# A change to a kernel

A Trainium2 kernel in raw Bass. Each change is traced through the code before it is run; then its result is given, and at the end why.

## The inputs

From the reference program:

~~~python
kernel_name = 'mk_prb_d1_jaxref_r8_287ab4'
~~~

The reference program's inputs, by name, type and shape:

~~~text
L0_attn_x: float32 [1, 2048, 128]
L0_attn_Wqkv: float32 [384, 128]
L0_attn_Wout: float32 [128, 128]
L0_attn_bout: float32 [128]
L0_ffn_wqkv: float32 [2, 128, 1536]
L0_ffn_q_scale: float32 [2, 64]
L0_ffn_k_scale: float32 [2, 64]
L0_ffn_wo: float32 [2, 512, 128]
L0_ffn_ln_g: float32 [2, 128]
L0_ffn_ln_b: float32 [2, 128]
L0_ffn_w1: float32 [2, 128, 682]
L0_ffn_b1: float32 [2, 682]
L0_ffn_w2: float32 [2, 341, 128]
L0_ffn_b2: float32 [2, 128]
~~~

## The kernel

This version passes the check below. Parts that the changes do not touch are left out, as marked.

~~~python
from contextlib import ExitStack
import numpy as np
import concourse.bass as bass
import concourse.mybir as mybir
from concourse.alu_op_type import AluOpType as ALU
F32 = mybir.dt.float32
BF16 = mybir.dt.bfloat16
ACT = mybir.ActivationFunctionType
AX = mybir.AxisListType
P = 128
N = 2048
DIM = 128
TILES = N // P
LAYERS = 2
HEADS, DH = 8, 64
HALF = DH // 2
INNER = HEADS * DH
WINDOW = 64
# ... lines 19 to 23 left out
WIDE = 512
SPANS = N // WIDE
MASKED = -1e30
PATCH, SHIFT = 20, 2
BLOCK = PATCH * SHIFT
PATCH_BLOCKS = 13
PATCHED = PATCH_BLOCKS * BLOCK
A_HEADS, A_DH = 16, 8
A_SCALE = A_DH ** -0.5
A_STEP = 2 * BLOCK
A_STEPS = -(-PATCHED // A_STEP)
# ... lines 35 to 39 left out
def constants():
# ... lines 41 to 45 left out
    scale = base[None, :] ** ((t.astype(np.float64)[:, None] - N // 2) / (WINDOW // 2))
    cos, sin = np.cos(freqs), np.sin(freqs)
    def table(parts):
        full = np.stack([np.concatenate(x, 1) for x in parts], 1).astype(np.float32)
        return np.ascontiguousarray(full.reshape(TILES, P, 2, DH).transpose(1, 0, 2, 3))
    qs, ks = scale * QK_SCALE, 1.0 / scale
    cos_t = table([(cos * qs, cos * qs), (cos * ks, cos * ks)])
    sin_t = table([(sin * qs, -sin * qs), (sin * ks, -sin * ks)])
    ident = np.eye(P, dtype=np.float32)
# ... lines 55 to 59 left out
    center = ident - 1.0 / P
    mean = np.full((P, P), 1.0 / P, np.float32)
    head_of = (np.arange(P)[:, None] % 32) // A_DH == np.arange(4)[None, :]
    key_head = np.arange(4 * PATCH) // PATCH
    value_head = (np.arange(P) % 32) // A_DH
    value_mask = np.zeros((P, P), np.float32)
    value_mask[:4 * PATCH] = key_head[:, None] == value_head[None, :]
    small = np.concatenate([ident, center, mean, value_mask, head_of], 1).astype(np.float32)
    masks = np.concatenate([ident, mask.reshape(P, -1)], 1).astype(np.float32)
    return {"cos_t": cos_t, "sin_t": sin_t, "small": small, "masks": masks}
def pack_vectors(ffn_b1, ffn_ln_g, ffn_ln_b, ffn_b2, attn_bout):
    b1 = np.zeros((LAYERS, 2, 3 * P), np.float32)
    b1[:, :, :HID] = np.reshape(ffn_b1, (LAYERS, 2, HID))
    rows = [b1.reshape(12, P), ffn_ln_g, ffn_ln_b, ffn_b2, np.reshape(attn_bout, (1, P))]
    return np.concatenate([np.asarray(r) for r in rows], 0).T
def after(eng, sem, count):
    if not isinstance(count, int) or count > 0:
        eng.wait_ge(sem, count)
def over_tiles(eng, step):
    for t in range(-2, 4):
        step(t, t % 2)
    with eng.Fori(2, TILES // 2 - 1) as i:
        step(i * 2, 0)
# ... lines 83 to 97 stand in the diff
          cos_d, sin_d, small_d, masks_d, out):
    ctx = ExitStack()
    with ctx:
        def sb(name, shape, dt=F32):
            return ctx.enter_context(nc.sbuf_tensor(name, shape, dt))
        def sem(name):
            return ctx.enter_context(nc.semaphore(name))
        small = sb("small", [P, 4 * P + 4])
        ident, center_w, mean_w = small[:, 0:P], small[:, P:2 * P], small[:, 2 * P:3 * P]
        value_mask, head_mask = small[:, 3 * P:4 * P], small[:, 4 * P:4 * P + 4]
        masks = sb("masks", [P, P + 2 * WIDE], BF16)
        ident_bf, usual_mask, first_mask = masks[:, 0:P], masks[:, P:P + WIDE], masks[:, P + WIDE:]
        cos_raw = sb("cos_raw", [P, TILES, 2, DH])
        sin_raw = sb("sin_raw", [P, TILES, 2, DH])
        cos_w = sb("cos_w", [P, TILES, 2, DH])
        sin_w = sb("sin_w", [P, TILES, 2, DH])
        qk_scale = sb("qk_scale", [P, LAYERS, 2, DH])
        a_wqkv_s = sb("a_wqkv_s", [P, 3 * DIM])
        a_wout_s = sb("a_wout_s", [P, DIM])
        wqkv_s = sb("wqkv_s", [P, LAYERS, 3 * INNER])
        wo_s = sb("wo_s", [P, LAYERS, CHUNKS, DIM])
        w1_s = sb("w1_s", [P, LAYERS, 2 * HID])
        w2_s = sb("w2_s", [P, LAYERS, 3, DIM])
        vectors = sb("vectors", [P, 19])
        b1_s = vectors[:, 0:12].rearrange("p (l a c) -> p l a c", l=LAYERS, a=2)
        vec_s = vectors[:, 12:19]
        b2_out = sb("b2_out", [P, 1])
        eps_s = sb("eps_s", [P, 2])
        x_raw = sb("x_raw", [P, TILES, DIM])
        xn_tok = sb("xn_tok", [P, TILES, DIM])
        stats = sb("stats", [P, TILES, 6])
        mv = sb("mv", [P, TILES, 2])
        ln0 = sb("ln0", [P, TILES])
        rstd0 = sb("rstd0", [P, TILES])
        xin = sb("xin", [P, 1 + N])
        x1 = sb("x1", [P, N])
        masks_f = x1[:, 0:P + 2 * WIDE]
        x1_shift = sb("x1_shift", [P, 1 + N])
        x_patch = sb("x_patch", [P, N])
        hn = xn_tok[:].rearrange("p t d -> p (t d)")
        stage = [sb(f"stage{i}", [P, P]) for i in range(2)]
# ... lines 139 to 149 left out
        v_off = [sb(f"v_off{i}", [P, INNER]) for i in range(2)]
# ... lines 151 to 156 left out
        o_t = sb("o_t", [P, INNER])
        def halves(tensor):
            return [tensor[:, 0:WIDE], tensor[:, WIDE:2 * WIDE]]
        ln_sq, ln_log, ln_rstd = halves(sq), halves(qkn), halves(rot1)
        gelu_s = halves(rot2)
        hh = probs[:].rearrange("p a k -> p (a k)").rearrange("p (a k) -> p a k", k=WIDE)
        hh = [hh[:, 0, :], hh[:, 1, :], probs_n[:, 0:4, :].rearrange("p a k -> p (a k)")]
        sum_t = probs_n[:, 4:8, :].rearrange("p a k -> p (a k)")
        out_s = o_t
        a_x = sb("a_x", [P, A_WIN])
        a_rep = sb("a_rep", [P, 4, 4, PATCH])
        a_q = sb("a_q", [P, A_WIN])
        a_k = sb("a_k", [P, 4, A_WIN])
        a_v = sb("a_v", [4 * PATCH, 4, DIM])
        a_max = sb("a_max", [P, A_HEADS])
        a_dif = sb("a_dif", [P, A_HEADS, PATCH])
        a_p = sb("a_p", [P, A_HEADS, PATCH])
        a_sum = sb("a_sum", [P, A_HEADS])
        a_inv = sb("a_inv", [P, A_HEADS])
        a_pn = sb("a_pn", [P, A_HEADS, PATCH])
        a_pt = sb("a_pt", [4 * PATCH, WIDE])
        a_o = sb("a_o", [P, DIM])
        ps = ctx.enter_context(nc.psum_tensor("ps", [P, 8 * WIDE], F32))
        def bank(b, n=1):
            return ps[:, b * WIDE:(b + n) * WIDE]
        qk_ps = bank(0, 2)
        v_ps = bank(2)
        s_ps = [bank(3), bank(4)]
        ot_ps = bank(5)
# ... lines 186 to 204 stand in the diff
        w_in = sem("w_in")
        fw_in = sem("fw_in")
        zeroed = sem("zeroed")
        stat_done = sem("stat_done")
        mv_done = sem("mv_done")
        ln0_done = sem("ln0_done")
        rstd0_done = sem("rstd0_done")
        xn_done = sem("xn_done")
        xn_tr = sem("xn_tr")
        xin0_done = sem("xin0_done")
# ... lines 215 to 222 left out
        a_dif_done = sem("a_dif_done")
# ... lines 224 to 226 left out
        a_pn_done = sem("a_pn_done")
        a_tp_done = sem("a_tp_done")
        a_pt_done = sem("a_pt_done")
        a_op_done = sem("a_op_done")
# ... lines 231 to 238 stand in the diff
        v_ready = sem("v_ready")
        sq_done = sem("sq_done")
        ss_done = sem("ss_done")
        lnss_done = sem("lnss_done")
        rnorm_done = sem("rnorm_done")
        qkn_done = sem("qkn_done")
        rot_done = sem("rot_done")
# ... lines 246 to 260 left out
        x1_shifted = sem("x1_shifted")
# ... lines 262 to 273 left out
        x2_done = sem("x2_done")
        tr_ready = sem("tr_ready")
        out_done = sem("out_done")
        stored = sem("stored")
# ... lines 278 to 287 stand in the diff
                sp.dma_start(qk_scale[:, :, part, :], scale.partition_broadcast(P)).then_inc(tab_in, 16)
            sp.dma_start(wqkv_s[:], wqkv.rearrange("l p n -> p l n")).then_inc(w_in, 16)
            sp.dma_start(wo_s[:], wo.rearrange("l (c p) n -> p l c n", p=P)).then_inc(w_in, 16)
            sp.dma_start(w1_s[:], w1.rearrange("l p n -> p l n")).then_inc(fw_in, 16)
            sp.dma_start(a_wout_s[:], a_wout_t).then_inc(fw_in, 16)
            for c, (at, size) in enumerate(HID_PARTS):
                sp.dma_start(w2_s[0:size, :, c, :],
                             w2[:, at:at + size, :].rearrange("l p n -> p l n")).then_inc(fw_in, 16)
            sp.dma_start(vectors[:], vectors_d).then_inc(fw_in, 16)
            def shift_values(n, parity):
# ... lines 298 to 304 stand in the diff
                        shift_values(t + layer * TILES, parity)
                over_tiles(sp, step)
            for j in range(SPANS):
                sp.wait_ge(out_done, j + 1)
                sp.dma_start(out[0, cols(j * WIDE, WIDE), :].rearrange("(q p) d -> p q d", p=P),
                             out_s[:].rearrange("p (q d) -> p q d", q=4)).then_inc(stored, 16)
            sp.wait_ge(stored, 16 * SPANS)
        @block.gpsimd
        def _(pool):
            pool.memset(xin[:, 0:1], 0.0).then_inc(zeroed, 1)
            pool.memset(x1_shift[:, 0:1], 0.0).then_inc(zeroed, 1)
            pool.memset(v_tok[1][:], 0.0).then_inc(zeroed, 1)
            pool.memset(k_t[0][:], 0.0).then_inc(zeroed, 1)
# ... lines 318 to 323 stand in the diff
                pool.tensor_copy(stage[parity][0:64, :], xin[0:64, cols(t * P + 1, P)]).then_inc(staged, 1)
                pool.tensor_copy(stage[parity][64:P, :], xin[64:P, cols(t * P, P)]).then_inc(staged, 1)
            def normalize(n, g, ended):
                after(pool, staged, ended)
                after(pool, x1_shifted, 2 * n - 4)
                after(pool, inv_done, 2 * n + (g + 1))
                after(pool, pt_ready, 2 * n + (g - 1))
                pool.tensor_tensor(probs_n[:, 4 * g:4 * g + 4, :], probs[:, 4 * g:4 * g + 4, :],
                                   row_inv[:, 4 * g:4 * g + 4].unsqueeze(2).broadcast_to([P, 4, P]),
                                   ALU.mult).then_inc(probs_n_done, 1)
            def shift_x1(n, t, ended):
                after(pool, probs_n_done, ended)
                after(pool, x1_done, n + 1)
# ... lines 337 to 349 stand in the diff
                        for g in range(2):
                            normalize(n, g, 2 * n + 6 if there(t + 2) else 2 * (n0 + TILES))
                    if there(t - 2):
# ... lines 353 to 370 stand in the diff
                    mm = pe.transpose(a_tp[0:4 * PATCH, g * P:(g + 1) * P],
                                      a_pn[:, 4 * g:4 * g + 4, :].rearrange("p h k -> p (h k)"), ident)
                mm.then_inc(a_tp_done, 1)
            def patch_scores(t):
                for j in range(4):
                    at = BLOCK * (j // 2) + j % 2
                    for g in range(QUADS):
                        mm = pe.matmul(a_s[32 * j:32 * j + 32, g, :],
# ... lines 379 to 381 left out
                mm.then_inc(a_s_done, 1)
            def weigh_patch_values(t):
                after(pe, a_pt_done, t + 1)
                after(pe, a_v_done, t + 1)
                after(pe, a_out_done, t)
                for j in range(4):
                    for g in range(QUADS):
                        mm = pe.matmul(a_op[32 * j:32 * j + 32, 32 * g:32 * g + 32],
                                       a_pt[:, g * P + 32 * j:g * P + 32 * j + 32],
                                       a_v[:, j, 32 * g:32 * g + 32], start=True, stop=True)
                mm.then_inc(a_op_done, 1)
            def project_patch_qk(t):
# ... lines 394 to 396 left out
                pe.matmul(a_q_ps, a_wqkv_s[:, 0:DIM], a_x[:], start=True, stop=True)
                pe.matmul(a_k_ps, a_wqkv_s[:, DIM:2 * DIM], a_x[:],
                          start=True, stop=True).then_inc(a_qk_done, 1)
            def project_patch_values(t):
                after(pe, a_v_done, t)
                for j in range(4):
                    mm = pe.matmul(a_vr[0:4 * PATCH, j * DIM:(j + 1) * DIM],
                                   a_rep[:, j, :, :].rearrange("p r i -> p (r i)"),
                                   a_wqkv_s[:, 2 * DIM:3 * DIM], start=True, stop=True)
                mm.then_inc(a_vr_done, 1)
            def patch_step(t):
                if there(t, A_STEPS):
                    after(pe, a_q_done, t + 1)
                    after(pe, a_k_done, t + 1)
                    after(pe, a_dif_done, t)
                if there(t - 1, A_STEPS):
                    turn_patch_probs(t - 1)
                if there(t, A_STEPS):
                    patch_scores(t)
                if there(t - 1, A_STEPS):
                    weigh_patch_values(t - 1)
                if there(t + 1, A_STEPS):
                    project_patch_qk(t + 1)
                    project_patch_values(t + 1)
# ... lines 421 to 438 stand in the diff
                              start=True, stop=True).then_inc(v_ready, 1)
                def turn(n):
                    after(pe, rot_done, 3 * n + 3)
                    after(pe, qkt_evac, 4 * n)
                    for part in range(2):
                        for c in range(CHUNKS):
                            at = part * INNER + c * P
                            pe.matmul(turn_ps[:, at:at + P], rot1[:, at:at + P], ident,
                                      start=True, stop=False, is_transpose=True)
                            mm = pe.matmul(turn_ps[:, at:at + P], rot2[:, at:at + P], ident,
                                           start=False, stop=True, is_transpose=True)
                        mm.then_inc(qkt_ready, 1)
                def scores(n, parity, g, mask):
# ... lines 452 to 454 left out
                    for cw in range(4):
                        c, w = 2 * g + cw // 2, cw % 2
                        mm = pe.matmul(s_ps[g][:, cw * P:(cw + 1) * P], q_diag[:, c, w, :],
                                       k_t[parity][:, c, w * WINDOW:w * WINDOW + P],
                                       start=False, stop=True, skip_group_check=True)
                    mm.then_inc(s_ready, 1)
                def turn_probs(n, g):
                    after(pe, probs_n_done, 2 * n + (g + 1))
                    for cw in range(4):
                        mm = pe.transpose(s_ps[g][:, cw * P:(cw + 1) * P], probs_n[:, 4 * g + cw, :], ident)
                    mm.then_inc(pt_ready, 1)
                def weigh_values(n, parity):
# ... lines 467 to 469 left out
                    for c in range(CHUNKS):
                        for w in range(2):
                            v = (v_off if w == 0 else v_tok)[parity]
                            for h in range(2):
                                head = (2 * c + h) * DH
                                mm = pe.matmul(ot_ps[64 * h:64 * h + 64, c * P + w * WINDOW:c * P + (w + 1) * WINDOW],
                                               v[:, head:head + DH],
                                               probs_t[:, 2 * c + w, h * WINDOW:(h + 1) * WINDOW],
                                               start=True, stop=True)
                    mm.then_inc(ot_ready, 1)
                def project_out(n):
                    after(pe, ot_evac, n + 1)
                    for c in range(CHUNKS):
                        mm = pe.matmul(y_ps[:, 0:P], wo_s[:, layer, c, :], o_t[:, c * P:(c + 1) * P],
                                       start=(c == 0), stop=(c == CHUNKS - 1))
                    mm.then_inc(y_ready, 1)
                def step(t, parity):
                    n = t + layer * TILES
                    if there(t):
# ... lines 489 to 496 stand in the diff
                        turn(n + 1)
                    if there(t):
                        turn_probs(n, 0)
                        turn_probs(n, 1)
                    if there(t + 1):
                        project_v(n + 1, 1 - parity)
                    if there(t - 1):
                        project_out(n - 1)
                over_tiles(pe, step)
                pe.wait_ge(x1_shifted, 2 * TILES * (layer + 1))
                def centered(j):
                    jj = SPANS * layer + j
                    after(pe, hn_scaled, jj - 1)
                    pe.matmul(cen_ps[j % 2], center_w, x1_shift[:, j * WIDE:(j + 1) * WIDE],
                              start=True, stop=True).then_inc(cen_ready, 1)
                centered(0)
                for j in range(SPANS):
                    jj = SPANS * layer + j
                    if j + 1 < SPANS:
                        centered(j + 1)
                    after(pe, ln_sq_done, jj + 1)
                    after(pe, ln_log_done, jj - 1)
                    pe.matmul(var_ps[j % 2], mean_w, ln_sq[j % 2], start=True, stop=True).then_inc(var_ready, 1)
                if layer == 0:
# ... lines 521 to 528 stand in the diff
                        pe.matmul(gate_ps[c % 2][0:size, :], w1_s[:, layer, HID + at:HID + at + size],
# ... lines 530 to 535 stand in the diff
                    for c, (at, size) in enumerate(HID_PARTS):
                        after(pe, hh_done, 3 * jj + (c + 1))
# ... lines 538 to 560 stand in the diff
                    after(act, a_op_done, t - 1)
                    act.copy(a_pt[:], a_tp[0:4 * PATCH, :]).then_inc(a_pt_done, 1)
                if there(t, A_STEPS):
                    after(act, a_dif_done, t + 1)
                    act.activation(a_p[:], a_dif[:], ACT.Exp).then_inc(a_p_done, 1)
                if there(t + 1, A_STEPS):
# ... lines 567 to 576 stand in the diff
                def inverse_norms(n):
                    after(act, ss_done, 2 * n + 2)
                    act.activation(lnss[:], ssc[:], ACT.Ln, scale=LN_SHIFT).then_inc(lnss_done, 1)
                    after(act, lnss_done, n + 1)
                    act.activation(rnorm[:], lnss[:], ACT.Exp, scale=-0.5, bias=eps_s[:, 1:2]).then_inc(rnorm_done, 1)
                def take_v(n, parity):
                    after(act, v_ready, n + 1)
                    after(act, v_off_in, 32 * n)
                    act.copy(v_tok[parity][:], v_ps).then_inc(v_evac, 1)
                def take_q(n):
                    after(act, qkt_ready, 2 * n + 1)
                    for h in range(2):
                        rows = slice(64 * h, 64 * h + 64)
                        act.copy(q_diag[rows, :, :, 64 * h:64 * h + 64].rearrange("p c w q -> p (c w) q"),
                                 turn_ps[rows, 0:INNER].rearrange("p (cw q) -> p cw q", q=WINDOW)
                                 ).then_inc(qkt_evac, 1)
                def take_k(n, parity, layers_last):
                    after(act, qkt_ready, 2 * n + 2)
                    k_new = turn_ps[:, INNER:].rearrange("p (c k) -> p c k", c=CHUNKS)
                    act.copy(k_t[parity][:, :, WINDOW:], k_new).then_inc(qkt_evac, 1)
                    if layers_last:
                        act.memzero(k_t[1 - parity][:, :, 0:WINDOW]).then_inc(qkt_evac, 1)
                    else:
                        act.copy(k_t[1 - parity][:, :, 0:WINDOW], k_new[:, :, WINDOW:]).then_inc(qkt_evac, 1)
                def exps(n, g):
                    after(act, max_done, 2 * n + (g + 1))
                    after(act, probs_n_done, 2 * n + (g - 1))
                    for cw in range(4):
                        k = 4 * g + cw
                        e = act.activation(probs[:, k, :], s_ps[g][:, cw * P:(cw + 1) * P], ACT.Exp,
                                           bias=neg_max[:, k:k + 1], accum_out=row_sum[:, k:k + 1])
                    e.then_inc(probs_done, 1)
                def take_o(n):
                    after(act, ot_ready, n + 1)
                    after(act, y_ready, n)
                    act.copy(o_t[:], ot_ps).then_inc(ot_evac, 1)
                def step(t, parity):
                    n = t + layer * TILES
# ... lines 615 to 621 stand in the diff
                    if there(t + 1):
                        take_q(n + 1)
                        take_k(n + 1, 1 - parity, isinstance(t, int) and t + 2 == TILES)
                    if there(t + 2):
                        inverse_norms(n + 2)
                    if there(t + 1):
                        take_v(n + 1, 1 - parity)
                over_tiles(act, step)
                def variance(j):
                    jj = SPANS * layer + j
                    after(act, cen_ready, jj + 1)
                    act.activation(ln_sq[j % 2], cen_ps[j % 2], ACT.Square).then_inc(ln_sq_done, 1)
                variance(0)
                for j in range(SPANS):
                    jj = SPANS * layer + j
                    if j + 1 < SPANS:
                        variance(j + 1)
                    after(act, var_ready, jj + 1)
                    act.activation(ln_log[j % 2], var_ps[j % 2], ACT.Ln, bias=eps_s[:, 0:1]).then_inc(ln_log_done, 1)
                    after(act, ln_log_done, jj + 1)
                    after(act, hn_scaled, jj - 1)
                    act.activation(ln_rstd[j % 2], ln_log[j % 2], ACT.Exp, scale=-0.5).then_inc(ln_rstd_done, 1)
# ... lines 644 to 671 stand in the diff
                after(dve, a_staged, 3 * t + 1)
                for s in range(SHIFT):
                    of = a_x[:, 0:A_STEP].rearrange("p (b i s) -> p b i s", b=2, s=SHIFT)[:, :, :, s]
                    dve.tensor_copy(a_rep[:].rearrange("p (b s) r i -> p b s r i", s=SHIFT)[:, :, s],
                                    of.unsqueeze(2).broadcast_to([P, 2, 4, PATCH])).then_inc(a_staged, 1)
            def patch_keys(t):
                after(dve, a_qk_done, t + 1)
                after(dve, a_s_done, t)
                dve.tensor_tensor(a_k[:], a_k_ps.unsqueeze(1).broadcast_to([P, 4, A_WIN]),
                                  head_mask.unsqueeze(2).broadcast_to([P, 4, A_WIN]),
                                  ALU.mult).then_inc(a_k_done, 1)
            def patch_values(t):
                after(dve, a_vr_done, t + 1)
                after(dve, a_op_done, t)
                dve.tensor_tensor(a_v[:], a_vr[0:4 * PATCH, :].rearrange("p (j d) -> p j d", j=4),
                                  value_mask[0:4 * PATCH, :].unsqueeze(1).broadcast_to([4 * PATCH, 4, DIM]),
                                  ALU.mult).then_inc(a_v_done, 1)
            def patch_differences(t):
# ... lines 690 to 694 left out
                dve.tensor_tensor(a_dif[:].rearrange("p (g h) k -> p g h k", g=4), s4,
                                  a_max[:].rearrange("p (g h) -> p g h", g=4).unsqueeze(3)
                                  .broadcast_to([P, 4, 4, PATCH]), ALU.subtract).then_inc(a_dif_done, 1)
            def patch_step(t):
                if there(t + 1, A_STEPS):
                    stage_patches(t + 1)
                if there(t, A_STEPS):
# ... lines 702 to 706 left out
                if there(t - 1, A_STEPS):
                    after(dve, a_op_done, t)
                    dve.tensor_copy(a_o[:], a_op[:, 0:DIM]).then_inc(a_o_done, 1)
                if not there(t, A_STEPS) and there(t + 1, A_STEPS):
                    patch_keys(0)
                if there(t, A_STEPS):
                    patch_values(t)
                    if there(t + 1, A_STEPS):
                        patch_keys(t + 1)
                    after(dve, a_inv_done, t + 1)
                    after(dve, a_tp_done, t)
                    dve.tensor_tensor(a_pn[:], a_p[:], a_inv[:].unsqueeze(2).broadcast_to([P, A_HEADS, PATCH]),
# ... lines 719 to 741 stand in the diff
                    after(dve, ss_done, 2 * n + 1)
                    dve.tensor_scalar(ssc[:], ss[:], NORM_FLOOR_SQ, None, ALU.max).then_inc(ss_done, 1)
                def unit(n):
                    after(dve, rnorm_done, n + 1)
                    after(dve, rot_done, 3 * n)
                    dve.tensor_tensor(qkn[:].rearrange("p (h d) -> p h d", d=DH),
                                      qk_ps.rearrange("p (h d) -> p h d", d=DH),
                                      rnorm[:].unsqueeze(2).broadcast_to([P, 2 * HEADS, DH]),
                                      ALU.mult).then_inc(qkn_done, 1)
                def rotate_cos(n, t):
                    cos = cos_w[:, cols(t, 1), :, :].rearrange("p a b d -> p (a b) d")
                    dve.tensor_tensor(rot1[:].rearrange("p (a h d) -> p a h d", a=2, d=DH),
                                      qkn[:].rearrange("p (a h d) -> p a h d", a=2, d=DH),
                                      cos.unsqueeze(2).broadcast_to([P, 2, HEADS, DH]),
                                      ALU.mult).then_inc(rot_done, 1)
                def rotate_sin(n, t, half):
                    after(dve, qkn_done, n + 1)
                    after(dve, qkt_ready, 2 * n)
                    of, to = half * HALF, (1 - half) * HALF
                    sin = sin_w[:, cols(t, 1), :, of:of + HALF].rearrange("p a b d -> p (a b) d")
                    dve.tensor_tensor(rot2[:].rearrange("p (a h d) -> p a h d", a=2, d=DH)[:, :, :, to:to + HALF],
                                      qkn[:].rearrange("p (a h d) -> p a h d", a=2, d=DH)[:, :, :, of:of + HALF],
                                      sin.unsqueeze(2).broadcast_to([P, 2, HEADS, HALF]),
                                      ALU.mult).then_inc(rot_done, 1)
# ... lines 766 to 775 left out
                                    s_ps[g].rearrange("p (c k) -> p c k", c=4)).then_inc(pt_evac, 1)
                def residual(n, t):
                    after(dve, y_ready, n + 1)
                    dve.tensor_tensor(x1[:, cols(t * P, P)], y_ps[:, 0:P], xin[:, cols(t * P + 1, P)],
# ... lines 780 to 785 stand in the diff
                        rotate_sin(n + 1, t + 1, 0)
                    if there(t):
                        maxima(n, 1)
                    if there(t + 1):
                        rotate_sin(n + 1, t + 1, 1)
                        rotate_cos(n + 1, t + 1)
# ... lines 792 to 798 stand in the diff
                        take_probs(n, 1)
                    if there(t + 2):
                        unit(n + 2)
                    if there(t - 1):
                        residual(n - 1, t - 1)
                over_tiles(dve, step)
                if layer == 0:
                    dve.wait_ge(fw_in, 16 * 6)
                for j in range(SPANS):
                    jj = SPANS * layer + j
                    span = slice(j * WIDE, (j + 1) * WIDE)
                    after(dve, ln_rstd_done, jj + 1)
                    dve.tensor_tensor(hn[:, span], cen_ps[j % 2], ln_rstd[j % 2], ALU.mult).then_inc(hn_scaled, 1)
                    after(dve, hn_scaled, jj + 1)
# ... lines 813 to 821 stand in the diff
                        after(dve, lin_ready, 3 * jj + (c + 1))
                        after(dve, ffn_ready, jj)
# ... lines 824 to 829 stand in the diff
                                                 vec_s[:, 4 + layer:5 + layer], x1[:, cols(j * WIDE, WIDE)],
                                                 ALU.add, ALU.add).then_inc(x2_done, 1)
# ... lines 832 to 842 stand in the diff
    named = {
        "x": inputs["L0_attn_x"],
        "a_wqkv_t": np.transpose(inputs["L0_attn_Wqkv"]),
        "a_wout_t": np.transpose(inputs["L0_attn_Wout"]),
# ... lines 847 to 862 left out
    out = nc.dram_tensor("out", (1, N, DIM), F32, kind="ExternalOutput").ap()
# ... lines 864 to 866 left out
~~~

## The check

Each version is built for the chip and then run in the instruction-level simulator with its race detector on. The run must end, and the outputs must be finite and agree with the reference within bounds. A version can fail by a data race, a semaphore race, a deadlock, NaN or inf, wrong values, a read of memory that it has not written, or a refusal by the build. The simulator fills memory that was never written with NaN and refuses most reads of bytes that still belong to an earlier tile.

## Change 1, to the kernel above

~~~diff
--- before.py
+++ after.py
@@ -83,15 +83,24 @@
         step(i * 2 + 1, 1)
     for t in range(TILES - 2, TILES + 1):
         step(t, t % 2)
+def is_at(t, value):
+    return isinstance(t, int) and t == value
 def there(t, count=TILES):
     return not isinstance(t, int) or 0 <= t < count
-def over_patches(eng, step):
+def over_patches(eng, step, in_front=lambda t: None):
     for t in range(-1, 2):
+        in_front(t)
         step(t)
     with eng.Fori(2, A_STEPS - 1) as t:
         step(t)
     for t in range(A_STEPS - 1, A_STEPS + 1):
+        in_front(t)
         step(t)
+def over_spans(eng, span):
+    span(0)
+    with eng.Fori(1, SPANS - 1) as j:
+        span(j)
+    span(SPANS - 1)
 def cols(start, size):
     return slice(start, start + size) if isinstance(start, int) else bass.ds(start, size)
 def build(nc, x, a_wqkv_t, a_wout_t, wqkv, q_scale, k_scale, wo, w1, w2, vectors_d,
@@ -186,19 +195,20 @@
         y_ps = ot_ps
         turn_ps = bank(6, 2)
         cen_ps = [bank(0), bank(1)]
-        var_ps = [bank(2), bank(3)]
-        gate_ps = [bank(0), bank(1)]
-        lin_ps = [bank(2), bank(3)]
-        ffn_ps = bank(4)
-        tr_ps = bank(5)
+        var_ps = [bank(2), bank(5)]
+        gate_ps = [bank(6), bank(7)]
+        lin_ps = [bank(3), bank(4)]
+        ffn_ps = bank(5)
+        tr_ps = bank(2)
         a_s = bank(0, 4).rearrange("p (g c) -> p g c", g=4)[:, :, 0:4 * PATCH]
         a_q_ps = bank(4)[:, 0:A_WIN]
         a_k_ps = bank(5)[:, 0:A_WIN]
         a_vr = bank(6)
         a_tp = bank(4)
         a_op = bank(7)
-        t0_ps = [bank(0), bank(1)]
-        x_in = sem("x_in")
+        t0_ps = bank(7)
+        x_in = [sem(f"x_in{g}") for g in range(SPANS)]
+        masks_in = sem("masks_in")
         const_in = sem("const_in")
         aw_in = sem("aw_in")
         tab_in = sem("tab_in")
@@ -231,8 +241,9 @@
         a_o_done = sem("a_o_done")
         a_ot_done = sem("a_ot_done")
         a_out_done = sem("a_out_done")
-        patch_done = sem("patch_done")
+        patch_rest_done = sem("patch_rest_done")
         tables_done = sem("tables_done")
+        b2_done = sem("b2_done")
         masks_done = sem("masks_done")
         staged = sem("staged")
         qk_ready = sem("qk_ready")
@@ -278,10 +289,10 @@
         block = ctx.enter_context(nc.Block())
         @block.sync
         def _(sp):
-            sp.dma_start(x_raw[:], x.rearrange("a (t p) d -> p (a t) d", p=P)).then_inc(x_in, 16)
-            sp.dma_start(small[:], small_d).then_inc(const_in, 16)
-            sp.dma_start(masks_f, masks_d).then_inc(const_in, 16)
-            sp.dma_start(a_wqkv_s[:], a_wqkv_t).then_inc(aw_in, 16)
+            for g in range(SPANS):
+                sp.dma_start(x_raw[:, 4 * g:4 * g + 4, :],
+                             x[0, g * WIDE:(g + 1) * WIDE, :].rearrange("(t p) d -> p t d", p=P)).then_inc(x_in[g], 16)
+            sp.dma_start(masks_f, masks_d).then_inc(masks_in, 16)
             sp.dma_start(cos_raw[:], cos_d).then_inc(tab_in, 16)
             sp.dma_start(sin_raw[:], sin_d).then_inc(tab_in, 16)
             for part, scale in enumerate((q_scale, k_scale)):
@@ -298,7 +309,7 @@
                 after(sp, v_evac, n + 1)
                 sp.dma_start(v_off[parity][0:WINDOW, :], v_tok[1 - parity][WINDOW:P, :]).then_inc(v_off_in, 16)
                 sp.dma_start(v_off[parity][WINDOW:P, :], v_tok[parity][0:WINDOW, :]).then_inc(v_off_in, 16)
-            sp.wait_ge(zeroed, 5)
+            sp.wait_ge(zeroed, 7)
             for layer in range(LAYERS):
                 def step(t, parity):
                     if there(t):
@@ -318,6 +329,23 @@
             pool.memset(eps_s[:, 0:1], LN_EPS).then_inc(zeroed, 1)
             pool.memset(eps_s[:, 1:2], LN_UNSHIFT).then_inc(zeroed, 1)
             pool.memset(q_diag[:], 0.0).then_inc(zeroed, 1)
+            for g in range(1, SPANS):
+                pool.wait_ge(rstd0_done, g + 1)
+                for t in range(4 * g, 4 * g + 4):
+                    pool.tensor_scalar(xn_tok[:, t, :], x_raw[:, t, :], mv[:, t, 0:1], rstd0[:, t:t + 1],
+                                       ALU.subtract, ALU.mult).then_inc(xn_done, 1)
+            pool.wait_ge(masks_in, 16)
+            pool.tensor_copy(masks[:], masks_f).then_inc(masks_done, 1)
+            def scale_tables(layer):
+                for raw, table in ((cos_raw, cos_w), (sin_raw, sin_w)):
+                    for part in range(2):
+                        pool.tensor_tensor(table[:, :, part, :], raw[:, :, part, :],
+                                           qk_scale[:, layer, part, :].unsqueeze(1).broadcast_to([P, TILES, DH]),
+                                           ALU.mult).then_inc(tables_done, 1)
+            pool.wait_ge(tab_in, 64)
+            scale_tables(0)
+            pool.wait_ge(xin0_done, SPANS)
+            pool.tensor_copy(x_patch[:, PATCHED:N], xin[:, 1 + PATCHED:1 + N]).then_inc(patch_rest_done, 1)
             def make_stage(n, t, parity):
                 after(pool, probs_n_done, 2 * n - 4)
                 after(pool, v_ready, n - 1)
@@ -337,13 +365,16 @@
                 pool.tensor_copy(x1_shift[0:64, cols(t * P, P)], x1[0:64, cols(t * P, P)]).then_inc(x1_shifted, 1)
                 pool.tensor_copy(x1_shift[64:P, cols(t * P + 1, P)], x1[64:P, cols(t * P, P)]).then_inc(x1_shifted, 1)
             for layer in range(LAYERS):
-                if layer == 0:
-                    pool.wait_ge(xin0_done, SPANS)
-                else:
-                    pool.wait_ge(x2_done, SPANS)
                 n0 = layer * TILES
                 def step(t, parity):
                     n = t + n0
+                    if is_at(t, -2):
+                        pool.wait_ge(tables_done, 4 * (layer + 1))
+                        pool.wait_ge(patch_rest_done, 1)
+                    if layer > 0 and is_at(t, -2):
+                        pool.wait_ge(x2_done, SPANS * (layer - 1) + 1)
+                    if layer > 0 and is_at(t, 0):
+                        pool.wait_ge(x2_done, SPANS * layer)
                     if there(t + 2):
                         make_stage(n + 2, t + 2, parity)
                     if there(t):
@@ -353,18 +384,25 @@
                         shift_x1(n - 2, t - 2, 2 * n + 2 if there(t) else 2 * n)
                 over_tiles(pool, step)
                 shift_x1(n0 + TILES - 1, TILES - 1, 2 * (n0 + TILES))
+                if layer < LAYERS - 1:
+                    pool.wait_ge(x1_shifted, 2 * (n0 + TILES))
+                    pool.wait_ge(rot_done, 3 * TILES * (layer + 1))
+                    scale_tables(layer + 1)
         @block.tensor
         def _(pe):
-            pe.wait_ge(const_in, 32)
-            for g in range(SPANS):
+            def turn_input(g):
                 pe.wait_ge(xn_done, 4 * g + 4)
-                if g >= 2:
-                    pe.wait_ge(xin0_done, g - 1)
+                after(pe, xin0_done, g)
                 for q in range(4):
-                    mm = pe.transpose(t0_ps[g % 2][:, q * P:(q + 1) * P], xn_tok[:, 4 * g + q, :], ident)
+                    mm = pe.transpose(t0_ps[:, q * P:(q + 1) * P], xn_tok[:, 4 * g + q, :], ident)
                 mm.then_inc(xn_tr, 1)
-            pe.wait_ge(aw_in, 16)
-            pe.wait_ge(xin0_done, SPANS)
+            def project_qk(layer, n, parity):
+                after(pe, staged, 2 * n + 2)
+                after(pe, qkn_done, n)
+                pe.matmul(qk_ps[:, 0:INNER], stage[parity][:], wqkv_s[:, layer, 0:INNER],
+                          start=True, stop=True)
+                pe.matmul(qk_ps[:, INNER:], stage[parity][:], wqkv_s[:, layer, INNER:2 * INNER],
+                          start=True, stop=True).then_inc(qk_ready, 1)
             def turn_patch_probs(t):
                 after(pe, a_pn_done, t + 1)
                 for g in range(QUADS):
@@ -421,18 +459,25 @@
                 if there(t - 1, A_STEPS):
                     after(pe, a_o_done, t)
                     pe.transpose(a_op[:, P:2 * P], a_o[:], ident).then_inc(a_ot_done, 1)
-            over_patches(pe, patch_step)
+            def in_front(t):
+                if t == -1:
+                    pe.wait_ge(const_in, 16)
+                    turn_input(0)
+                    pe.wait_ge(aw_in, 16)
+                if t == 0:
+                    turn_input(1)
+                if t == 1:
+                    turn_input(2)
+                    turn_input(3)
+                    pe.wait_ge(xin0_done, SPANS)
+                if t == A_STEPS:
+                    pe.wait_ge(w_in, 32)
+                    pe.wait_ge(a_dif_done, A_STEPS)
+                    project_qk(0, 0, 0)
+            over_patches(pe, patch_step, in_front)
             pe.wait_ge(a_out_done, A_STEPS)
-            pe.wait_ge(w_in, 32)
             pe.wait_ge(masks_done, 1)
             for layer in range(LAYERS):
-                def project_qk(n, parity):
-                    after(pe, staged, 2 * n + 2)
-                    after(pe, qkn_done, n)
-                    pe.matmul(qk_ps[:, 0:INNER], stage[parity][:], wqkv_s[:, layer, 0:INNER],
-                              start=True, stop=True)
-                    pe.matmul(qk_ps[:, INNER:], stage[parity][:], wqkv_s[:, layer, INNER:2 * INNER],
-                              start=True, stop=True).then_inc(qk_ready, 1)
                 def project_v(n, parity):
                     after(pe, v_evac, n)
                     pe.matmul(v_ps, stage[parity][:], wqkv_s[:, layer, 2 * INNER:],
@@ -489,8 +534,8 @@
                         mask = first_mask if isinstance(t, int) and t == 0 else usual_mask
                         scores(n, parity, 0, mask)
                         scores(n, parity, 1, mask)
-                    if there(t + 2):
-                        project_qk(n + 2, parity)
+                    if there(t + 2) and not is_at(t, -2):
+                        project_qk(layer, n + 2, parity)
                     if there(t - 1):
                         weigh_values(n - 1, 1 - parity)
                     if there(t + 1):
@@ -521,8 +566,14 @@
                     pe.wait_ge(fw_in, 16 * 6)
                 pe.wait_ge(hn_done, SPANS * (layer + 1))
                 if layer == LAYERS - 1:
-                    pe.wait_ge(patch_done, 1)
-                with pe.Fori(0, SPANS) as j:
+                    pe.wait_ge(patch_rest_done, 1)
+                def turn_out(j):
+                    after(pe, x2_done, SPANS * layer + j + 1)
+                    after(pe, out_done, j)
+                    for q in range(4):
+                        mm = pe.transpose(tr_ps[:, q * P:(q + 1) * P], sum_t[:, q * P:(q + 1) * P], ident)
+                    mm.then_inc(tr_ready, 1)
+                def span(j):
                     jj = j + SPANS * layer
                     for c, (at, size) in enumerate(HID_PARTS):
                         after(pe, hh_done, 3 * jj if c < 2 else 3 * jj + 1)
@@ -530,6 +581,10 @@
                                   hn[:, cols(j * WIDE, WIDE)], start=True, stop=True).then_inc(gate_ready, 1)
                         pe.matmul(lin_ps[c % 2][0:size, :], w1_s[:, layer, at:at + size],
                                   hn[:, cols(j * WIDE, WIDE)], start=True, stop=True).then_inc(lin_ready, 1)
+                    if layer == LAYERS - 1 and there(j - 1, SPANS):
+                        turn_out(j - 1)
+                    if layer < LAYERS - 1 and is_at(j, SPANS - 1):
+                        project_qk(layer + 1, TILES * (layer + 1), 0)
                     after(pe, x2_done, jj)
                     if layer == LAYERS - 1:
                         pe.matmul(ffn_ps, a_wout_s[:], x_patch[:, cols(j * WIDE, WIDE)], start=True, stop=False)
@@ -538,23 +593,25 @@
                         mm = pe.matmul(ffn_ps, w2_s[0:size, layer, c, :], hh[c][0:size, :],
                                        start=(c == 0 and layer < LAYERS - 1), stop=(c == 2))
                     mm.then_inc(ffn_ready, 1)
-                    if layer == LAYERS - 1:
-                        after(pe, x2_done, jj + 1)
-                        after(pe, out_done, j)
-                        for q in range(4):
-                            mm = pe.transpose(tr_ps[:, q * P:(q + 1) * P], sum_t[:, q * P:(q + 1) * P], ident)
-                        mm.then_inc(tr_ready, 1)
+                over_spans(pe, span)
+                if layer == LAYERS - 1:
+                    turn_out(SPANS - 1)
         @block.scalar
         def _(act):
+            act.dma_start(small[:], small_d).then_inc(const_in, 16)
+            act.dma_start(a_wqkv_s[:], a_wqkv_t).then_inc(aw_in, 16)
             act.preload_act_table_set("natural_log_exp_and_others")
             act.wait_ge(zeroed, 7)
-            act.wait_ge(mv_done, TILES)
-            act.activation(ln0[:], mv[:, :, 1], ACT.Ln, bias=eps_s[:, 0:1]).then_inc(ln0_done, 1)
-            act.wait_ge(ln0_done, 1)
-            act.activation(rstd0[:], ln0[:], ACT.Exp, scale=-0.5).then_inc(rstd0_done, 1)
-            for g in range(SPANS):
+            def input_rstd(g):
+                act.wait_ge(mv_done, 4 * g + 4)
+                act.activation(ln0[:, 4 * g:4 * g + 4], mv[:, 4 * g:4 * g + 4, 1], ACT.Ln,
+                               bias=eps_s[:, 0:1]).then_inc(ln0_done, 1)
+                act.wait_ge(ln0_done, g + 1)
+                act.activation(rstd0[:, 4 * g:4 * g + 4], ln0[:, 4 * g:4 * g + 4], ACT.Exp,
+                               scale=-0.5).then_inc(rstd0_done, 1)
+            def take_input(g):
                 act.wait_ge(xn_tr, g + 1)
-                act.copy(xin[:, 1 + g * WIDE:1 + (g + 1) * WIDE], t0_ps[g % 2]).then_inc(xin0_done, 1)
+                act.copy(xin[:, 1 + g * WIDE:1 + (g + 1) * WIDE], t0_ps).then_inc(xin0_done, 1)
             def patch_step(t):
                 if there(t - 1, A_STEPS):
                     after(act, a_tp_done, t)
@@ -567,10 +624,20 @@
                     after(act, a_qk_done, t + 2)
                     after(act, a_s_done, t + 1)
                     act.mul(a_q[:], a_q_ps, A_SCALE).then_inc(a_q_done, 1)
-            over_patches(act, patch_step)
+            def in_front(t):
+                if t == -1:
+                    input_rstd(0)
+                    take_input(0)
+                    input_rstd(1)
+                if t == 0:
+                    take_input(1)
+                    input_rstd(2)
+                if t == 1:
+                    take_input(2)
+                    input_rstd(3)
+                    take_input(3)
+            over_patches(act, patch_step, in_front)
             for layer in range(LAYERS):
-                if layer:
-                    act.preload_act_table_set("natural_log_exp_and_others")
                 def norms(n):
                     after(act, qk_ready, n + 1)
                     act.activation(sq[:], qk_ps, ACT.Square).then_inc(sq_done, 1)
@@ -615,7 +682,7 @@
                     if there(t):
                         exps(n, 0)
                         exps(n, 1)
-                    if there(t + 2):
+                    if there(t + 2) and not (layer > 0 and is_at(t, -2)):
                         norms(n + 2)
                     if there(t - 1):
                         take_o(n - 1)
@@ -644,28 +711,26 @@
                 act.preload_act_table_set("gelu_and_others")
                 if layer == 0:
                     act.wait_ge(fw_in, 16 * 6)
-                with act.Fori(0, SPANS) as j:
+                def span(j):
                     jj = j + SPANS * layer
                     for c, (at, size) in enumerate(HID_PARTS):
                         after(act, gate_ready, 3 * jj + (c + 1))
                         after(act, hh_done, 3 * jj if c < 2 else 3 * jj + 1)
                         act.activation(gelu_s[c % 2][0:size, :], gate_ps[c % 2][0:size, :], ACT.Gelu,
                                        bias=b1_s[0:size, layer, 1, c:c + 1]).then_inc(gelu_done, 1)
+                over_spans(act, span)
+                if layer < LAYERS - 1:
+                    norms(TILES * (layer + 1))
+                    act.preload_act_table_set("natural_log_exp_and_others")
         @block.vector
         def _(dve):
-            dve.wait_ge(x_in, 16)
-            for t in range(TILES):
-                dve.bn_stats(stats[:, t, :], x_raw[:, t, :]).then_inc(stat_done, 1)
-            for t in range(TILES):
-                dve.wait_ge(stat_done, t + 1)
-                dve.bn_aggr(mv[:, t, :], stats[:, t, :]).then_inc(mv_done, 1)
-            dve.wait_ge(rstd0_done, 1)
-            for t in range(TILES):
-                dve.tensor_scalar(xn_tok[:, t, :], x_raw[:, t, :], mv[:, t, 0:1], rstd0[:, t:t + 1],
-                                  ALU.subtract, ALU.mult).then_inc(xn_done, 1)
-            dve.wait_ge(const_in, 32)
-            dve.tensor_copy(masks[:], masks_f).then_inc(masks_done, 1)
-            dve.wait_ge(xin0_done, SPANS)
+            def input_stats(g):
+                dve.wait_ge(x_in[g], 16)
+                for t in range(4 * g, 4 * g + 4):
+                    dve.bn_stats(stats[:, t, :], x_raw[:, t, :]).then_inc(stat_done, 1)
+                for t in range(4 * g, 4 * g + 4):
+                    dve.wait_ge(stat_done, t + 1)
+                    dve.bn_aggr(mv[:, t, :], stats[:, t, :]).then_inc(mv_done, 1)
             def stage_patches(t):
                 after(dve, a_vr_done, t)
                 dve.tensor_copy(a_x[:], xin[:, cols(t * A_STEP + 1, A_WIN)]).then_inc(a_staged, 1)
@@ -719,23 +784,29 @@
                                       ALU.mult).then_inc(a_pn_done, 1)
                 if there(t - 1, A_STEPS):
                     after(dve, a_ot_done, t)
+                    blocks = PATCH_BLOCKS - 2 * (A_STEPS - 1) if is_at(t, A_STEPS) else 2
                     for s in range(SHIFT):
                         to = x_patch[:, cols((t - 1) * A_STEP, A_STEP)].rearrange("p (b i s) -> p b i s", b=2, s=SHIFT)
                         of = a_op[:, P:2 * P].rearrange("p (b s i) -> p b s i", b=2, s=SHIFT)
-                        o = dve.tensor_copy(to[:, :, :, s], of[:, :, s, 0:PATCH])
+                        o = dve.tensor_copy(to[:, 0:blocks, :, s], of[:, 0:blocks, s, 0:PATCH])
                     o.then_inc(a_out_done, 1)
-            over_patches(dve, patch_step)
-            dve.wait_ge(a_out_done, A_STEPS)
-            dve.tensor_copy(x_patch[:, PATCHED:N], xin[:, 1 + PATCHED:1 + N]).then_inc(patch_done, 1)
-            dve.wait_ge(tab_in, 64)
+            def in_front(t):
+                if t == -1:
+                    input_stats(0)
+                    dve.wait_ge(rstd0_done, 1)
+                    for q in range(4):
+                        dve.tensor_scalar(xn_tok[:, q, :], x_raw[:, q, :], mv[:, q, 0:1], rstd0[:, q:q + 1],
+                                          ALU.subtract, ALU.mult).then_inc(xn_done, 1)
+                    input_stats(1)
+                    dve.wait_ge(const_in, 16)
+                    dve.wait_ge(xin0_done, 1)
+                if t == 0:
+                    input_stats(2)
+                if t == 1:
+                    input_stats(3)
+                    dve.wait_ge(xin0_done, 2)
+            over_patches(dve, patch_step, in_front)
             for layer in range(LAYERS):
-                after(dve, rot_done, 3 * TILES * layer)
-                for raw, table in ((cos_raw, cos_w), (sin_raw, sin_w)):
-                    for part in range(2):
-                        dve.tensor_tensor(table[:, :, part, :], raw[:, :, part, :],
-                                          qk_scale[:, layer, part, :].unsqueeze(1).broadcast_to([P, TILES, DH]),
-                                          ALU.mult).then_inc(tables_done, 1)
-                dve.wait_ge(tables_done, 4 * (layer + 1))
                 def sum_squares(n):
                     after(dve, sq_done, n + 1)
                     dve.reduce_sum(ss[:], sq[:].rearrange("p (h d) -> p h d", d=DH), AX.X).then_inc(ss_done, 1)
@@ -780,6 +851,8 @@
                                       ALU.add).then_inc(x1_done, 1)
                 def step(t, parity):
                     n = t + layer * TILES
+                    if is_at(t, -1):
+                        dve.wait_ge(tables_done, 4 * (layer + 1))
                     if there(t):
                         maxima(n, 0)
                     if there(t + 1):
@@ -792,7 +865,7 @@
                     if there(t):
                         invert(n, 0)
                         invert(n, 1)
-                    if there(t + 2):
+                    if there(t + 2) and not (layer > 0 and is_at(t, -2)):
                         sum_squares(n + 2)
                     if there(t):
                         take_probs(n, 0)
@@ -813,9 +886,15 @@
                     dve.tensor_scalar(hn[:, span], hn[:, span], vec_s[:, layer:layer + 1],
                                       vec_s[:, 2 + layer:3 + layer], ALU.mult, ALU.add).then_inc(hn_done, 1)
                 if layer == LAYERS - 1:
-                    dve.tensor_tensor(b2_out[:], vec_s[:, 5:6], vec_s[:, 6:7], ALU.add).then_inc(tables_done, 1)
-                    dve.wait_ge(tables_done, 4 * LAYERS + 1)
-                with dve.Fori(0, SPANS) as j:
+                    dve.tensor_tensor(b2_out[:], vec_s[:, 5:6], vec_s[:, 6:7], ALU.add).then_inc(b2_done, 1)
+                    dve.wait_ge(b2_done, 1)
+                def put_out(j):
+                    after(dve, tr_ready, j + 1)
+                    after(dve, stored, 16 * j)
+                    dve.tensor_tensor(out_s[:], tr_ps,
+                                      x_raw[:].rearrange("p t d -> p (t d)")[:, cols(j * WIDE, WIDE)],
+                                      ALU.add).then_inc(out_done, 1)
+                def span(j):
                     jj = j + SPANS * layer
                     for c, (at, size) in enumerate(HID_PARTS):
                         after(dve, gelu_done, 3 * jj + (c + 1))
@@ -824,6 +903,10 @@
                         dve.scalar_tensor_tensor(hh[c][0:size, :], lin_ps[c % 2][0:size, :],
                                                  b1_s[0:size, layer, 0, c:c + 1], gelu_s[c % 2][0:size, :],
                                                  ALU.add, ALU.mult).then_inc(hh_done, 1)
+                    if layer < LAYERS - 1 and is_at(j, SPANS - 1):
+                        sum_squares(TILES * (layer + 1))
+                    if layer == LAYERS - 1 and there(j - 1, SPANS):
+                        put_out(j - 1)
                     after(dve, ffn_ready, jj + 1)
                     if layer < LAYERS - 1:
                         dve.scalar_tensor_tensor(xin[:, cols(j * WIDE + 1, WIDE)], ffn_ps,
@@ -832,11 +915,9 @@
                     else:
                         dve.scalar_tensor_tensor(sum_t, ffn_ps, b2_out[:], x1[:, cols(j * WIDE, WIDE)],
                                                  ALU.add, ALU.add).then_inc(x2_done, 1)
-                        after(dve, tr_ready, j + 1)
-                        after(dve, stored, 16 * j)
-                        dve.tensor_tensor(out_s[:], tr_ps,
-                                          x_raw[:].rearrange("p t d -> p (t d)")[:, cols(j * WIDE, WIDE)],
-                                          ALU.add).then_inc(out_done, 1)
+                over_spans(dve, span)
+                if layer == LAYERS - 1:
+                    put_out(SPANS - 1)
 def kernel(**inputs):
     import concourse.bacc as bacc
     from concourse.bass_utils import run_bass_kernel_spmd
~~~

### Trace

1. Hunks in order.
 - Helpers `is_at`, `over_spans` (0, loop 1..2, 3) and the `in_front` hook in `over_patches`.
 - PSUM: `var_ps` 2/5, `gate_ps` 6/7, `lin_ps` 3/4, `ffn_ps` 5, `tr_ps` 2, `t0_ps` 7. Semaphores `x_in[g]`, `masks_in`, `patch_rest_done`, `b2_done`.
 - SP: x arrives in four DMAs; `small` and `a_wqkv_s` move to the scalar queue; `zeroed` wait 5 becomes 7.
 - Pool: normalizes groups 1 to 3, converts masks, scales tables, copies the `x_patch` rest; its layer start waits become staged.
 - PE: `turn_input`, early `project_qk` for n=0 and n=16, `turn_out` one span late.
 - Scalar: `input_rstd`, `take_input`, early `norms(16)`.
 - Vector: `input_stats`, group 0 normalization, a short last patch, early `sum_squares(16)`, delayed `put_out`.

2. Input pipeline: can it deadlock? Vector at t=-1 does stats 0, waits `rstd0_done` 1, normalizes, does stats 1, then waits `xin0_done` 1. Scalar does `input_rstd(0)` (`mv_done` 4), `take_input(0)` (`xn_tr` 1), `input_rstd(1)` (`mv_done` 8). PE does `turn_input(0)` on `xn_done` 4. All are fed. At t=0 PE needs `xn_done` 8 from Pool, which needs `rstd0_done` 2, already issued. At t=1 `turn_input(3)` needs `xn_done` 16, so `rstd0_done` 4, so `mv_done` 16 from vector's `input_stats(3)`. Vector reaches that after its patch_step(0), whose `a_qk_done` 2 comes from PE's patch_step(0), before PE's hook at 1. Scalar's `take_input(2)` precedes `input_rstd(3)` and needs only `xn_done` 12. No cycle appears.

3. `xn_done` has two incrementers. Can Pool's counts satisfy PE's wait for 4? Pool's first increment follows `rstd0_done` 2, which scalar gives after `take_input(0)`, which waits `xn_tr` 1, which PE gives after `xn_done` 4. Vector's four are in first, closed by `act.wait_ge(xn_tr, g + 1)`. Pool's reads of `x_raw` and `mv` are covered through `rstd0_done` and `mv_done`.

4. Bank 7 serves both `t0_ps` and `a_op`. Within input, `after(pe, xin0_done, g)` guards reuse. The first `a_op` write is `weigh_patch_values(0)` in patch_step(1), after `pe.wait_ge(xin0_done, SPANS)` in the hook for 1. It closes.

5. Does vector read `xin` before it is written? A_STEPS is 7. `stage_patches(0)` reads from column 1; patch 1 from 81; both windows lie inside group 0, given that `A_WIN` is at most a 512-column bank. Patch 6 starts at 481 and crosses into group 1, but `xin0_done` 2 is waited for at t=1. Pool's rest copy waits for all four.

6. `x_patch`: do the two writers overlap? At t=7 `blocks` is 13-12=1, so vector writes 480..519; Pool writes 520..2047. PE waits `a_out_done` 7 and `patch_rest_done` 1 before reading. Disjoint and ordered.

7. Early `project_qk(0, 0, 0)` writes banks 0 and 1, shared with `a_s`. PE waits `a_dif_done` 7, the last differences reading `a_s`; the maxima they subtract come earlier. The `staged` 2 wait needs Pool to pass `tab_in` 64, `masks_in` and `xin0_done` 4, none depending on PE's later work. PE skips t=-2 later, so n=0 is computed once.

8. Masks: `masks_f` aliases `x1`, and vector no longer converts. The first `x1` write, `residual(0)`, follows `y_ready`, from PE after `masks_done` 1. It closes.

9. Tables: vector waits `tables_done` 4*(layer+1) at t=-1, where its first rotation happens. Pool rewrites `cos_w`/`sin_w` only after `rot_done` 48, the last layer-0 rotation. `b2_done` removes a second incrementer from `tables_done`.

10. Pool layer 1 starts on `x2_done` 1. At t=-2 and -1 it stages tiles 0 and 1, reading columns 0..256, while span 0 fills 1..512 and column 0 is the memset zero. At t=0, before tile 2 and the first `normalize`, it waits `x2_done` 4. Later spans write from column 513, so no overlap.

11. Early layer-1 start in span 3. PE: `staged` 34 needs `x2_done` 1, satisfied by span 0; `qkn_done` 16 is done. Banks 0/1 were `cen_ps`, read by vector before `hn_done` 4, which PE waited for; `gate_ps` has moved to 6/7. Scalar's `norms(16)` follows its span-3 gelus and writes `sq`, alias of `ln_sq`; `qk_ready` 17 comes after the variance matmuls, and the Trainium skill's TensorE page states that matmuls complete in program order. Vector's `sum_squares(16)` waits `sq_done` 17 before `ffn_ready`; nothing feeding it waits on the last x2. Scalar and vector skip their layer-1 t=-2 copies, so the counts match.

12. Does `norms(16)` run Square with the wrong table? It runs before the preload, under the gelu set. The ScalarE page says cheap functions appear in every set as filler and lists square in the 1-ULP group; membership in that set is not spelled out, but by that page a missing set is normally loaded before the activation that needs it. Small risk. `inverse_norms(16)` comes after the new preload.

13. Other banks. `var_ps[1]` on bank 5 was `y_ps`: PE waits `x1_shifted`, which follows `x1_done`. `ffn_ps` on 5 and `tr_ps` on 2 follow the Ln reads through `hn_done`. Gate banks 6/7 were `turn_ps`, evacuated by scalar before its variance work. Layer 1's `turn(16)` waits `rot_done` 51, behind scalar's rnorm, issued after the gelus. `scores` on 3/4 follow `hh_done`, which PE waited for in ffn. Bank 5's `weigh_values(16)` follows probabilities gated by Pool's `x2_done` 4.

14. Delayed output. Layer 1, j=0: no `turn_out`. j=1: PE issues gate/lin, then `turn_out(0)` on `x2_done` 5 and `out_done` 0. Vector does hh, then `put_out(0)` on `tr_ready` 1, then ffn. Vector overwrites `sum_t` only after `tr_ready`, so the transpose has read it; `hh[2]` uses `probs_n` heads 0..3 and `sum_t` 4..7. In the middle trip j=2, `turn_out(1)` waits `out_done` 1, so bank 2 is free. At the end `turn_out(3)` and `put_out(3)` run; SP gets four `out_done`.

15. New operands: Pool's `tensor_scalar`, `tensor_copy` and `tensor_tensor` touch SBUF only, as Pool must. Its two pointer scalars are both fp32. The scalar-queue DMAs are allowed.

16. Nothing found leads to a fault. The riskiest new access is Pool's staging of layer-1 tiles 0 and 1 while vector is still filling `xin`, closed by `pool.wait_ge(x2_done, SPANS * (layer - 1) + 1)` and the full wait at t=0. The forecast is a pass; the residual risk lies in the left-out waits and the table set for Square.

Verdict before the run: it passes the check (chance of passing: 83 in 100).

### Result

The version passed the check.

## Why change 1 passed

A near version failed with a data race:

~~~text
RaceCondition: Serialization hazard (Pool instruction with Q7 core 4 reading SBUF partitions 64-79 then Pool instruction with Q7 core 0 reading SBUF partitions 64-79): the earlier instruction is Pool instruction #30 and engine Pool is only synchronized with Pool instructions through #24 when the current instruction issues; two Q7 cores both reading, or both writing, the same 16 SBUF partitions at the same time can corrupt data and hang the Pool engine (seen on trn2 hardware). Make the Pool engine wait for the earlier instruction's completion before it issues the current one.
Earlier instruction:
[cut]
~~~

From that version to this one:

~~~diff
--- before.py
+++ after.py
@@ -369,4 +369,7 @@
                 def step(t, parity):
                     n = t + n0
+                    if is_at(t, -2):
+                        pool.wait_ge(tables_done, 4 * (layer + 1))
+                        pool.wait_ge(patch_rest_done, 1)
                     if layer > 0 and is_at(t, -2):
                         pool.wait_ge(x2_done, SPANS * (layer - 1) + 1)
@@ -383,4 +386,5 @@
                 shift_x1(n0 + TILES - 1, TILES - 1, 2 * (n0 + TILES))
                 if layer < LAYERS - 1:
+                    pool.wait_ge(x1_shifted, 2 * (n0 + TILES))
                     pool.wait_ge(rot_done, 3 * TILES * (layer + 1))
                     scale_tables(layer + 1)
@@ -781,8 +785,9 @@
                 if there(t - 1, A_STEPS):
                     after(dve, a_ot_done, t)
+                    blocks = PATCH_BLOCKS - 2 * (A_STEPS - 1) if is_at(t, A_STEPS) else 2
                     for s in range(SHIFT):
                         to = x_patch[:, cols((t - 1) * A_STEP, A_STEP)].rearrange("p (b i s) -> p b i s", b=2, s=SHIFT)
                         of = a_op[:, P:2 * P].rearrange("p (b s i) -> p b s i", b=2, s=SHIFT)
-                        o = dve.tensor_copy(to[:, :, :, s], of[:, :, s, 0:PATCH])
+                        o = dve.tensor_copy(to[:, 0:blocks, :, s], of[:, 0:blocks, s, 0:PATCH])
                     o.then_inc(a_out_done, 1)
             def in_front(t):
~~~

It could most easily have broken on Pool. The change gives Pool full 128-partition work (`scale_tables(0)`, the `x_patch` copy) just before staging, where `make_stage` copies `stage[parity][64:P, :], xin[64:P, cols(t * P, P)]`, starting at partition 64.

Q7 cores count from an operand's start partition. In the full-width instruction core 4 reads partitions 64-79; in the copy starting at 64, core 0 does. The message states the rule: without a wait for the earlier instruction's completion, this is a hazard. The GPSIMD page agrees that consecutive Pool instructions are no barrier between cores; its own example is a stale read.

The near version lacked `pool.wait_ge(tables_done, 4 * (layer + 1))` and `pool.wait_ge(patch_rest_done, 1)` at `is_at(t, -2)`. Its message fits exactly this shape, core 4 then core 0 on partitions 64-79. The pair is likely the `x_patch` copy or a table multiply, then the upper staging copy; the operands are cut.

The passing version waits for 4 table increments and 1 patch increment before staging. `pool.wait_ge(x1_shifted, 2 * (n0 + TILES))`, a wait for 32, protects the reverse order, upper-half `shift_x1` then full-width `scale_tables(1)`; removing it alone is not run. The `blocks` lines mend a separate fault that the message does not name: without them vector's last patch writes columns 480 to 559 of `x_patch`, which overlaps Pool's copy from column 520.

The trace in hindsight. The forecast was right, but the trace did not reach the risk the near run exposes. Step 15 checked Pool's memories and scalars, not its cores, and step 9 omitted the Pool waits at t=-2. The cross-engine orders in steps 3, 6, 10 and 11 help carry the rest.

Step 5 is false: "both windows lie inside group 0, given that `A_WIN` is at most a 512-column bank". Group 0 fills columns 1 to 512; a 512-wide window from 81 would end at 592, so patch 1 fits only if `A_WIN` is at most 432. `A_WIN` is left out; the pass shows no such fault in the simulator.

Step 7's remark on the maxima rests on left-out lines. Step 12's table doubt caused no failure in the check; the chip remains unsettled.

To carry over. When work moved onto Pool puts full-width instructions next to ones starting at partition 64, check for a wait on the earlier instruction's completion between them, in both orders.
